# Gated cross-attention plus MoE kernel: reordering of the sync queue's loads and stores, and moving of buffer-release waits between engines

A Trainium2 kernel in raw Bass, reviewed for correctness before it was run.

## The reference

~~~python
import numpy as np
import jax
import jax.numpy as jnp
def _softmax(x, axis=-1):
    return jax.nn.softmax(x, axis=axis)
def _gelu(x):
    return jax.nn.gelu(x, approximate=True)
def _silu(x):
    return jax.nn.silu(x)
def _sigmoid(x):
    return jax.nn.sigmoid(x)
def _layernorm(x, axis=-1, eps=1e-05):
    m = jnp.mean(x, axis=axis, keepdims=True)
    v = jnp.var(x, axis=axis, keepdims=True)
    return (x - m) / jnp.sqrt(v + eps)
def _scatter_add(tgt, idx, src, axis=0):
    return tgt.at[idx].add(src)
def _segment_sum(src, seg, n):
    return jax.ops.segment_sum(src, seg, n)
kernel_name = 'mk_flamingo_gated_d1_seqx_r8_c86733'
def setup_inputs(seed: int=0):
    np.random.seed(seed)
    _w = jnp.asarray
    def _rec_inputs():
        import jax
        import jax.numpy as jnp
        _rk = jax.random.key(seed)
        x = -0.0003929 + 0.9999 * jax.random.normal(jax.random.fold_in(_rk, 1), (32, 56, 128), jnp.float32)
        _lenS = 56 - jax.random.randint(jax.random.fold_in(_rk, 7), (32,), 0, max(1, 56 // 4) + 1, jnp.int32)
        _lenS2 = 1500 - jax.random.randint(jax.random.fold_in(_rk, 8), (32,), 0, max(1, 1500 // 4) + 1, jnp.int32)
        _ctx_768P = jax.random.normal(jax.random.fold_in(_rk, 11), (32, 16, 96), jnp.float32)
        _ctx_768c = jax.random.dirichlet(jax.random.fold_in(_rk, 511), 0.3 * jnp.ones((16,), jnp.float32), (32, 1500))
        _ctx_768t = jnp.einsum('bsk,bkd->bsd', _ctx_768c, _ctx_768P)
        _ctx_768t = _ctx_768t * jax.lax.rsqrt(jnp.mean(jnp.square(_ctx_768t)) + 1e-12) * 0.953939
        ctx_768 = 2.09791e-05 + 1.00001 * (_ctx_768t + 0.3 * jax.random.normal(jax.random.fold_in(_rk, 611), (32, 1500, 96), jnp.float32))
        _g = jax.random.normal(jax.random.fold_in(_rk, 9001), (2, 1), jnp.float32)
        _g = jnp.sign(_g) * jnp.maximum(jnp.abs(_g), 1.0) + (_g == 0) * 1.0
        g_xattn = _g[0]
        g_ffn = _g[1]
        return (x, ctx_768, g_xattn, g_ffn)
    x, ctx_768, g_xattn, g_ffn = _rec_inputs()
    def _L0_xattn_setup():
        import jax, jax.numpy as jnp
        import numpy as np
        QUERY_DIM = 128
        KEY_DIM = 96
        NUM_HEADS = 16
        HEAD_DIM = QUERY_DIM // NUM_HEADS
        SCALE = HEAD_DIM ** (-0.5)
        key = jax.random.key(seed)
        ks = jax.random.split(key, 11)
        B, Nq, Nk = (4, 512, 128)
        s_q = QUERY_DIM ** (-0.5)
        s_k = KEY_DIM ** (-0.5)
        return {'query': jax.random.normal(ks[0], (B, Nq, QUERY_DIM), jnp.float32), 'key': jax.random.normal(ks[1], (B, Nk, KEY_DIM), jnp.float32), 'value': jax.random.normal(ks[2], (B, Nk, KEY_DIM), jnp.float32), 'Wq': jax.random.normal(ks[3], (QUERY_DIM, QUERY_DIM), jnp.float32) * s_q, 'bq': jnp.zeros((QUERY_DIM,), jnp.float32), 'Wk': jax.random.normal(ks[4], (KEY_DIM, QUERY_DIM), jnp.float32) * s_k, 'bk': jnp.zeros((QUERY_DIM,), jnp.float32), 'Wv': jax.random.normal(ks[5], (KEY_DIM, QUERY_DIM), jnp.float32) * s_k, 'bv': jnp.zeros((QUERY_DIM,), jnp.float32), 'Wo': jax.random.normal(ks[6], (QUERY_DIM, QUERY_DIM), jnp.float32) * s_q, 'bo': jnp.zeros((QUERY_DIM,), jnp.float32)}
    _L0_xattn_all = _L0_xattn_setup()
    _L0_xattn_in = {k: v for k, v in _L0_xattn_all.items() if k in ('Wq', 'bq', 'Wk', 'bk', 'Wv', 'bv', 'Wo', 'bo')}
    del _L0_xattn_all
    def _L0_ffn_setup():
        import jax, jax.numpy as jnp
        import numpy as np
        B, T, D, H, E, K = (2, 256, 128, 512, 8, 2)
        EPS = 1e-12
        def moe_forward(x, Wg, bg, W1, b1, W2, b2):
            gates = jax.nn.softmax(x @ Wg + bg, axis=-1)
            _, top_idx = jax.lax.top_k(gates, K)
            mask = jax.nn.one_hot(top_idx, E, dtype=gates.dtype).sum(axis=-2)
            g = gates * mask
            g = g / jnp.maximum(jnp.sum(jnp.abs(g), axis=-1, keepdims=True), EPS)
            h = jnp.einsum('btd,edh->bteh', x, W1) + b1[None, None]
            h = jax.nn.gelu(h, approximate=False)
            eo = jnp.einsum('bteh,ehd->bted', h, W2) + b2[None, None]
            return jnp.einsum('bte,bted->btd', g, eo)
        key = jax.random.key(seed)
        ks = jax.random.split(key, 8)
        s_d = 1.0 / np.sqrt(D)
        s_h = 1.0 / np.sqrt(H)
        return {'x': jax.random.normal(ks[0], (B, T, D), dtype=jnp.float32), 'Wg': jax.random.uniform(ks[1], (D, E), jnp.float32, -s_d, s_d), 'bg': jax.random.uniform(ks[2], (E,), jnp.float32, -s_d, s_d), 'W1': jax.random.uniform(ks[3], (E, D, H), jnp.float32, -s_d, s_d), 'b1': jax.random.uniform(ks[4], (E, H), jnp.float32, -s_d, s_d), 'W2': jax.random.uniform(ks[5], (E, H, D), jnp.float32, -s_h, s_h), 'b2': jax.random.uniform(ks[6], (E, D), jnp.float32, -s_h, s_h)}
    _L0_ffn_all = _L0_ffn_setup()
    _L0_ffn_in = {k: v for k, v in _L0_ffn_all.items() if k in ('Wg', 'bg', 'W1', 'b1', 'W2', 'b2')}
    del _L0_ffn_all
    return {'x': x, 'ctx_768': ctx_768, 'g_xattn': g_xattn, 'g_ffn': g_ffn, 'L0_xattn_Wq': _L0_xattn_in['Wq'], 'L0_xattn_bq': _L0_xattn_in['bq'], 'L0_xattn_Wk': _L0_xattn_in['Wk'], 'L0_xattn_bk': _L0_xattn_in['bk'], 'L0_xattn_Wv': _L0_xattn_in['Wv'], 'L0_xattn_bv': _L0_xattn_in['bv'], 'L0_xattn_Wo': _L0_xattn_in['Wo'], 'L0_xattn_bo': _L0_xattn_in['bo'], 'L0_ffn_Wg': _L0_ffn_in['Wg'], 'L0_ffn_bg': _L0_ffn_in['bg'], 'L0_ffn_W1': _L0_ffn_in['W1'], 'L0_ffn_b1': _L0_ffn_in['b1'], 'L0_ffn_W2': _L0_ffn_in['W2'], 'L0_ffn_b2': _L0_ffn_in['b2']}
def reference(x, ctx_768, g_xattn, g_ffn, L0_xattn_Wq, L0_xattn_bq, L0_xattn_Wk, L0_xattn_bk, L0_xattn_Wv, L0_xattn_bv, L0_xattn_Wo, L0_xattn_bo, L0_ffn_Wg, L0_ffn_bg, L0_ffn_W1, L0_ffn_b1, L0_ffn_W2, L0_ffn_b2):
    import jax
    import jax.numpy as jnp
    def _L0_xattn_ref(query, key, value, Wq, bq, Wk, bk, Wv, bv, Wo, bo):
        import jax, jax.numpy as jnp
        import numpy as np
        QUERY_DIM = 128
        KEY_DIM = 96
        NUM_HEADS = 16
        HEAD_DIM = QUERY_DIM // NUM_HEADS
        SCALE = HEAD_DIM ** (-0.5)
        B, Nq, _ = query.shape
        Nk = key.shape[1]
        q = (query @ Wq + bq).reshape(B, Nq, NUM_HEADS, HEAD_DIM).transpose(0, 2, 1, 3)
        k = (key @ Wk + bk).reshape(B, Nk, NUM_HEADS, HEAD_DIM).transpose(0, 2, 1, 3)
        v = (value @ Wv + bv).reshape(B, Nk, NUM_HEADS, HEAD_DIM).transpose(0, 2, 1, 3)
        attn = jnp.einsum('bhqd,bhkd->bhqk', q, k) * SCALE
        attn = jax.nn.softmax(attn, axis=-1)
        out = jnp.einsum('bhqk,bhkd->bhqd', attn, v)
        out = out.transpose(0, 2, 1, 3).reshape(B, Nq, QUERY_DIM)
        return out @ Wo + bo
    def _L0_ffn_ref(x, Wg, bg, W1, b1, W2, b2):
        import jax, jax.numpy as jnp
        import numpy as np
        B, T, D, H, E, K = (2, 256, 128, 512, 8, 2)
        EPS = 1e-12
        def moe_forward(x, Wg, bg, W1, b1, W2, b2):
            gates = jax.nn.softmax(x @ Wg + bg, axis=-1)
            _, top_idx = jax.lax.top_k(gates, K)
            mask = jax.nn.one_hot(top_idx, E, dtype=gates.dtype).sum(axis=-2)
            g = gates * mask
            g = g / jnp.maximum(jnp.sum(jnp.abs(g), axis=-1, keepdims=True), EPS)
            h = jnp.einsum('btd,edh->bteh', x, W1) + b1[None, None]
            h = jax.nn.gelu(h, approximate=False)
            eo = jnp.einsum('bteh,ehd->bted', h, W2) + b2[None, None]
            return jnp.einsum('bte,bted->btd', g, eo)
        return moe_forward(x, Wg, bg, W1, b1, W2, b2)
    x = x + jnp.tanh(g_xattn[0]) * _L0_xattn_ref(_layernorm(x, axis=-1), ctx_768, ctx_768, L0_xattn_Wq, L0_xattn_bq, L0_xattn_Wk, L0_xattn_bk, L0_xattn_Wv, L0_xattn_bv, L0_xattn_Wo, L0_xattn_bo)
    x = x + jnp.tanh(g_ffn[0]) * _L0_ffn_ref(_layernorm(x, axis=-1), L0_ffn_Wg, L0_ffn_bg, L0_ffn_W1, L0_ffn_b1, L0_ffn_W2, L0_ffn_b2)
    return x
_drawn_inputs = setup_inputs
def setup_inputs(seed=0):
    import zlib
    import numpy as np
    out = dict(_drawn_inputs(seed))
    spreads = {'L0_xattn_bq': (0.0, 0.319),
     'L0_xattn_bk': (0.0, 0.8),
     'L0_xattn_bv': (0.0, 0.1),
     'L0_xattn_bo': (0.0, 0.1)}
    factors = {'L0_ffn_b1': 4.862, 'L0_ffn_b2': 3.496}
    for name, (base, spread) in spreads.items():
        noise = np.random.default_rng([zlib.crc32(name.encode()), seed]).standard_normal(out[name].shape)
        drawn = base * np.exp(spread * noise) if base else spread * noise
        out[name] = jnp.asarray(drawn.astype(out[name].dtype))
    for name, factor in factors.items():
        out[name] = (out[name] * factor).astype(out[name].dtype)
    return out
~~~

## The kernel before

This version passed the check below.

Parts that the change does not touch are left out, as marked.

~~~python
from contextlib import ExitStack
import concourse.bass as bass
from concourse import mybir
F32 = mybir.dt.float32
F32R = mybir.dt.float32r
ALU = mybir.AluOpType
ACT = mybir.ActivationFunctionType
AX_X = mybir.AxisListType.X
P = 128
def gated_xattn_moe(nc, x, ctx, g_xattn, g_ffn, Wq, bq, Wk, bk, Wv, bv, Wo, bo,
                    Wg, bg, W1, b1, W2, b2, out):
    B, NQ, D = x.shape
    _, NK, KD = ctx.shape
    HEADS = 16
    HD = D // HEADS
    SCALE = float(HD) ** -0.5
    LN_EPS, GATE_EPS = 1e-5, 1e-12
    KT = 12
    KP = NK // KT
    HQ = HEADS * NQ
    HALF = HQ // 2
    CR = KD + 2
    GT = 4
    NG = KT // GT
    MT = HQ // P
    MC = 3
    CK = NK // MC
    PAIRS = HEADS // 2
    PQ = 2 * NQ
    VW = 32
    J, R = 4, 2
    TOK = B * NQ
    TT = TOK // P
    NE, HID = W1.shape[0], W1.shape[2]
    SL = HID // P
    CH = TOK // HALF
    TOP = 2
    GATE_STEPS = 19
    SMALL = 15
    assert KT * KP == NK and MT * P == HQ and TT * P == TOK and CH * HALF == TOK
    assert MC * CK == NK and D == P and NQ % TT == 0
    with ExitStack() as stack:
        def sb(name, shape, dt=F32):
            return stack.enter_context(nc.sbuf_tensor(name, shape, dt))
        def psum(name, shape):
            return stack.enter_context(nc.psum_tensor(name, shape, F32))
        def sem(name):
            return stack.enter_context(nc.semaphore(name))
        x1_dram = nc.dram_tensor("x1_scratch", [TOK, D], F32, kind="Internal").ap()
# ... lines 50 to 131 left out
        x_res_loaded = [sem(f"x_res_loaded{k}") for k in range(2)]
        x1_stored = [sem(f"x1_stored{k}") for k in range(2)]
        x1_loaded = sem("x1_loaded")
        out_stored = sem("out_stored")
# ... lines 136 to 176 left out
        x2_h_ready = sem("x2_h_ready")
        x2_l_ready = sem("x2_l_ready")
        logits_done = sem("logits_done")
        gate_step = sem("gate_step")
        gates_transposed = sem("gates_transposed")
        gates_copied = sem("gates_copied")
        hidden_done = sem("hidden_done")
        gelu_done = sem("gelu_done")
        spread_done = sem("spread_done")
        gated_done = sem("gated_done")
        summed = sem("summed")
        sum_copied = sem("sum_copied")
        y_transposed = sem("y_transposed")
        y_ready = sem("y_ready")
        ctx_v = ctx.rearrange("b (p t) c -> b p t c", t=KT)
        x_tok = x.rearrange("b q d -> (b q) d").rearrange("(p t) d -> p t d", t=TT)
        x1_b = x1_dram.rearrange("(b q) d -> b q d", q=NQ)
        x1_tok = x1_dram.rearrange("(p t) d -> p t d", t=TT)
        out_tok = out.rearrange("b q d -> (b q) d").rearrange("(p t) d -> p t d", t=TT)
        def row(v):
            return v.rearrange("(a n) -> a n", a=1)
        def spread(v, shape):
            return v.to_broadcast(shape)
        def batches(engine, main):
            main(0, 0, True, False)
            with engine.Fori(0, (B - 2) // 2) as i:
                main(2 * i + 1, 1, False, False)
                main(2 * i + 2, 0, False, False)
            main(B - 1, 1, False, True)
        block = stack.enter_context(nc.Block())
        @block.sync
        def _(sp):
            sp.dma_start(tok[:], x_tok).then_inc(tok_loaded, 16)
            for b in range(2):
                sp.dma_start(nat[b][:, :, 1:1 + KD], ctx_v[b]).then_inc(nat_loaded[b], 16)
                sp.dma_start(x_res[b][:], x[b]).then_inc(x_res_loaded[b], 16)
            def load(b, k):
                sp.wait_ge(ctx_transposed, NG * b - NG)
                sp.dma_start(nat[k][:, :, 1:1 + KD], ctx_v[b]).then_inc(nat_loaded[k], 16)
                sp.wait_ge(x_bo_ready, b - 1)
                sp.dma_start(x_res[k][:], x[b]).then_inc(x_res_loaded[k], 16)
            def store(b, k):
                sp.wait_ge(x1_ready, b + 1)
                sp.dma_start(x1_b[b], x1[k][:]).then_inc(x1_stored[k], 16)
            load(2, 0)
            load(3, 1)
            with sp.Fori(0, (B - 4) // 2) as i:
                for k in range(2):
                    load(2 * i + 4 + k, k)
                    store(2 * i + k, k)
            for e in range(NE):
                if e >= 2:
                    sp.wait_ge(w1_split, e - 1)
                sp.dma_start(w1[e % 2][:], W1[e]).then_inc(w1_loaded[e % 2], 16)
            sp.dma_start(w2[:], W2.rearrange("e (s p) d -> p (e s) d", p=P)).then_inc(w2_loaded, 16)
            for b in range(B - 4, B):
                store(b, b % 2)
            for k in range(2):
                sp.wait_ge(x1_stored[k], 16 * (B // 2))
            sp.dma_start(tok[:], x1_tok).then_inc(x1_loaded, 16)
            for n in range(4):
                sp.wait_ge(y_ready, n + 1)
                tiles = slice(4 * n, min(4 * n + 4, TT))
                sp.dma_start(out_tok[:, tiles], y_sb[:, tiles]).then_inc(out_stored, 16)
            sp.wait_ge(out_stored, 64)
        @block.gpsimd
        def _(pool):
            for k in range(2):
                for c in (0, CR - 1):
                    last = nc.gpsimd.memset(nat[k][:, :, c:c + 1], 1.0)
                last.then_inc(frames_ready, 1)
            nc.gpsimd.memset(ident[:], 0.0)
            nc.gpsimd.memset(head_mask[:], 1.0)
            nc.gpsimd.memset(lower[:], 1.0)
            nc.gpsimd.memset(pick_f[:], 0.0).then_inc(frames_ready, 1)
            pool.wait_ge(frames_ready, 3)
            nc.gpsimd.affine_select(out=ident[:], in_=ident[:], compare_op=ALU.not_equal, fill=1.0,
                                    base=0, pattern=[[-1, P]], channel_multiplier=1).then_inc(consts_ready, 1)
            nc.gpsimd.affine_select(out=head_mask[:], in_=head_mask[:], compare_op=ALU.is_ge, fill=0.0,
                                    base=0, pattern=[[-HD, HEADS]], channel_multiplier=1).then_inc(consts_ready, 1)
            pool.wait_ge(consts_ready, 2)
            nc.gpsimd.affine_select(out=head_mask[:], in_=head_mask[:], compare_op=ALU.is_ge, fill=0.0,
                                    base=HD - 1, pattern=[[HD, HEADS]], channel_multiplier=-1).then_inc(consts_ready, 1)
            nc.gpsimd.affine_select(out=lower[:], in_=lower[:], compare_op=ALU.is_gt, fill=0.0,
                                    base=0, pattern=[[1, NE], [-1, NE]], channel_multiplier=0).then_inc(consts_ready, 1)
            nc.gpsimd.affine_select(out=pick_f[:], in_=pick_f[:], compare_op=ALU.not_equal, fill=1.0,
                                    base=0, pattern=[[-1, NE], [0, P]], channel_multiplier=1).then_inc(consts_ready, 1)
            pool.wait_ge(consts_ready, 5)
            nc.gpsimd.affine_select(out=pick_f[:], in_=pick_f[:], compare_op=ALU.not_equal, fill=1.0,
                                    base=-NE, pattern=[[-1, NE], [0, P]], channel_multiplier=1).then_inc(consts_ready, 1)
            pool.wait_ge(consts_ready, 6)
            nc.gpsimd.memset(val[0][:, :, :, HD * 2:VW], 1.0)
            nc.gpsimd.memset(val[1][:, :, :, HD * 2:VW], 1.0).then_inc(frames_ready, 1)
            pool.wait_ge(q_copied, CH)
            pool.wait_ge(bo_ready, 1)
            def diagonal(b, k, first, last):
                if not first:
                    pool.wait_ge(q_folded, 2 * b)
                nc.gpsimd.tensor_tensor(
                    out=q_diag[:],
                    in0=qT_all[:, bass.ds(b * NQ, NQ)].rearrange("p (a q) -> p a q", a=1).to_broadcast([P, HEADS, NQ]),
                    in1=head_mask[:].rearrange("p (h a) -> p h a", a=1).to_broadcast([P, HEADS, NQ]),
                    op=ALU.mult).then_inc(q_diag_ready, 1)
                pool.wait_ge(x_res_loaded[k], 16 * (b // 2) + 16 if isinstance(b, int) else 8 * (b - k) + 16)
                if not (first or isinstance(b, int) and b < 2):
                    pool.wait_ge(x1_ready, b - 1)
                nc.gpsimd.tensor_tensor(out=x_bo[k][:], in0=x_res[k][:], in1=bo_gated[:],
                                        op=ALU.add).then_inc(x_bo_ready, 1)
            diagonal(0, 0, True, False)
            diagonal(1, 1, False, False)
            with pool.Fori(0, (B - 2) // 2) as i:
                for k in range(2):
                    diagonal(2 * i + 2 + k, k, False, False)
            for e in range(NE):
                pool.wait_ge(w1_loaded[e % 2], 16 * (e // 2) + 16)
                nc.gpsimd.tensor_copy(w1_h[:, e], w1[e % 2][:]).then_inc(w1_h_ready, 1)
                pool.wait_ge(w1_h_ready, e + 1)
                nc.gpsimd.tensor_tensor(out=w1_l[:, e], in0=w1[e % 2][:], in1=w1_h[:, e].bitcast(F32),
                                        op=ALU.subtract).then_inc(w1_split, 1)
        @block.scalar
        def _(act):
            act.dma_start(gate_in[:, 0:1], row(g_xattn).to_broadcast([P, 1])).then_inc(small_loaded, 16)
            act.dma_start(gate_in[:, 1:2], row(g_ffn).to_broadcast([P, 1])).then_inc(small_loaded, 16)
            act.dma_start(wq[:], Wq).then_inc(small_loaded, 16)
            act.dma_start(bq_c[:], bq.rearrange("(p a) -> p a", a=1)).then_inc(small_loaded, 16)
            act.dma_start(wk_rows[1:1 + KD, :], Wk).then_inc(small_loaded, 16)
            act.dma_start(wk_rows[CR - 1:CR, :], row(bk)).then_inc(small_loaded, 16)
            act.dma_start(wv_rows[1:1 + KD, :], Wv).then_inc(small_loaded, 16)
            act.dma_start(wv_rows[CR - 1:CR, :], row(bv)).then_inc(small_loaded, 16)
            act.dma_start(bo_b[:], row(bo).to_broadcast([NQ, D])).then_inc(small_loaded, 16)
            act.dma_start(wo[:], Wo).then_inc(small_loaded, 16)
            act.dma_start(wg[:], Wg).then_inc(small_loaded, 16)
            act.dma_start(bg_b[:], row(bg).to_broadcast([P, NE])).then_inc(small_loaded, 16)
            act.dma_start(b1_rows[:], b1.rearrange("e (s p) -> (e s) p", p=P)).then_inc(small_loaded, 16)
            act.dma_start(b2_r[0:NE, :], b2).then_inc(small_loaded, 16)
            act.dma_start(b2_r[NE:2 * NE, :], b2).then_inc(small_loaded, 16)
            act.wait_ge(small_loaded, SMALL * 16)
            def norm_act(n):
                act.wait_ge(ln_step, 8 * n + 3)
                nc.scalar.activation(squares, tok_c[:], ACT.Square).then_inc(ln_act, 1)
                act.wait_ge(ln_step, 8 * n + 5)
                nc.scalar.activation(ln_std[:], ln_var[:], ACT.Sqrt).then_inc(ln_act, 1)
            norm_act(0)
            nc.scalar.activation(gate_tanh[:], gate_in[:], ACT.Tanh).then_inc(tanh_ready, 1)
            act.wait_ge(wk_transposed, 1)
            nc.scalar.activation(b1_c[:], misc_ps[:, P:P + NE * SL], ACT.Copy)
            nc.scalar.activation(wk_fold[:], misc_ps[:, 0:CR], ACT.Copy).then_inc(wk_copied, 1)
            xnT_tok = xnT[:].rearrange("f (p t) -> f t p", t=TT)
            for n in range(4):
# ... lines 326 to 352 left out
            for n in range(2):
                q_high(0, 0, n)
            def main(b, k, first, last):
                for t in range(KT):
                    act.wait_ge(scored, KT * b + t + 1)
                    if not (first and t < 2):
                        act.wait_ge(pv_done, KT * b + t - 1)
                    nc.scalar.activation(prob[t % 2][:].rearrange("p (n q) -> p n q", n=2),
                                         scores_ps[0:KP, t % 2, :, 0:HALF], ACT.Exp,
                                         scale=SCALE).then_inc(exp_done, 1)
                    if t == 0 and not first:
                        finish_acc(b - 1)
                    if t == 0 and not last:
                        ctx_high(b + 1, 1 - k, 0)
                        ctx_high(b + 1, 1 - k, 1)
                    if t == 1 and not last:
                        ctx_high(b + 1, 1 - k, 2)
                    if t in (2, 3) and not last:
                        q_high(b + 1, 1 - k, t - 2)
                    if t == 3 and not first:
                        finish_heads(b - 1)
            batches(act, main)
# ... lines 375 to 384 left out
            with act.Fori(0, CH) as n:
                for u in range(NE * SL):
# ... lines 387 to 389 left out
                    nc.scalar.activation(gelu[:, u % 3, :], scores_ps[:, (u % 4) // 2, u % 2, 0:HALF], ACT.Gelu,
                                         bias=b1_c[:, u:u + 1]).then_inc(gelu_done, 1)
                act.wait_ge(summed, 32 * n + 32)
                nc.scalar.activation(xnT[:, bass.ds(n * HALF, HALF)], pv_ps[:, 0:HALF],
                                     ACT.Copy).then_inc(sum_copied, 1)
        @block.vector
        def _(dve):
# ... lines 397 to 440 left out
                dve.wait_ge(q_h_ready, 2 * b + n + 1)
                nc.vector.tensor_tensor(q_l[k][:, n * HALF:(n + 1) * HALF], prep_ps[0:CR, 1 - n, 0:HALF],
                                        q_h[k][:, n * HALF:(n + 1) * HALF].bitcast(F32),
                                        ALU.subtract).then_inc(q_l_ready, 1)
            def values(b, k, g):
                dve.wait_ge(val_done, NG * b + g + 1)
                nc.vector.tensor_copy(val[k][:, GT * g:GT * g + GT, :, 0:2 * HD],
                                      misc_ps[0:KP, :].rearrange("k (t p d) -> k t p d", t=GT, d=2 * HD)
                                      ).then_inc(val_copied, 1)
            def reduce_tile(b, j):
                for c in range(MC):
                    n = MC * j + c
                    dve.wait_ge(max_scored, MT * MC * b + n + 1)
                    nc.vector.reduce_max(part_max[:, j, c:c + 1], prep_ps[:, (n + 1) % 2, 0:CK],
                                         AX_X).then_inc(max_reduced, 1)
            def negate_max(b):
                dve.wait_ge(max_reduced, MT * MC * (b + 1))
                nc.vector.tensor_reduce(neg_max[:], part_max[:], AX_X, ALU.max, negate=True).then_inc(neg_max_ready, 1)
            def copy_row(b, k):
                dve.wait_ge(max_row_done, b + 1)
                nc.vector.tensor_copy(q_h[k][0:1, 0:512], prep_ps[0:1, 0, :]).then_inc(max_row_copied, 1)
                nc.vector.tensor_copy(q_h[k][0:1, 512:HQ], prep_ps[0:1, 1, 0:HQ - 512]).then_inc(max_row_copied, 1)
            def normalise(b):
                v = misc_ps[0:NQ, :].rearrange("q (r a j w) -> q r a j w", r=R, a=2, j=J)
                dve.wait_ge(acc_transposed, b + 1)
                nc.vector.reciprocal(den_inv[:].rearrange("q (n a) -> q n a", a=1),
                                     misc_ps[0:NQ, :].rearrange("q (n w) -> q n w", w=VW)[:, :, 2 * HD:2 * HD + 1]
                                     ).then_inc(den_ready, 1)
                dve.wait_ge(den_ready, b + 1)
                for a in range(2):
                    for r in range(R):
                        o = heads[:].rearrange("q (r j a d) -> q r a j d", r=R, j=J, a=2)[:, r, a]
                        d = den_inv[:].rearrange("q (r a j w) -> q r a j w", r=R, a=2, w=1)[:, r, a]
                        ins = nc.vector.tensor_tensor(o, v[:, r, a, :, HD * a:HD * a + HD],
                                                      d.to_broadcast([NQ, J, HD]), ALU.mult)
                ins.then_inc(heads_ready, 1)
            def residual(b, k, first):
                dve.wait_ge(projected, b + 1)
                dve.wait_ge(x_bo_ready, b + 1)
                if not first:
                    dve.wait_ge(x1_stored[k], 16 * (b // 2) if isinstance(b, int) else 8 * (b - k))
                nc.vector.scalar_tensor_tensor(out=x1[k][:], in0=misc_ps[0:NQ, 0:D], scalar=gate_tanh[0:NQ, 0:1],
                                               in1=x_bo[k][:], op0=ALU.mult, op1=ALU.add).then_inc(x1_ready, 1)
            for g in range(NG):
                ctx_low(0, 0, g)
            for n in range(2):
                q_low(0, 0, n)
            for j in range(MT):
                if j < NG:
                    values(0, 0, j)
                reduce_tile(0, j)
            negate_max(0)
            copy_row(0, 0)
            def main(b, k, first, last):
                for t in range(KT):
                    if not last:
                        c, m = b + 1, 1 - k
                        if t == 0:
                            ctx_low(c, m, 0)
                            ctx_low(c, m, 1)
                        if t == 1:
                            ctx_low(c, m, 2)
                        if t in (2, 3):
                            q_low(c, m, t - 2)
                        if 4 <= t <= 10:
                            reduce_tile(c, t - 4)
                    if not first:
                        if t == 2:
                            normalise(b - 1)
                        if t == 4:
                            residual(b - 1, 1 - k, isinstance(b, int) and b < 3)
                    if not last and 5 <= t <= 7:
                        values(c, m, t - 5)
                if not last:
                    negate_max(b + 1)
                    copy_row(b + 1, 1 - k)
            batches(dve, main)
            normalise(B - 1)
            residual(B - 1, 1, False)
            dve.wait_ge(x1_loaded, 16)
            norm(1)
            for n in range(4):
                dve.wait_ge(x2_h_ready, n + 1)
                w = min(4, TT - 4 * n) * P
                nc.vector.tensor_tensor(x2_l[:, 512 * n:512 * n + w], scores_ps[:, n // 2, n % 2, 0:w],
                                        x2_h[:, 512 * n:512 * n + w].bitcast(F32), ALU.subtract).then_inc(x2_l_ready, 1)
            steps = [0]
            def step(ins):
                steps[0] += 1
                ins.then_inc(gate_step, 1)
                dve.wait_ge(gate_step, steps[0])
            def over_experts(v):
                return v.rearrange("p (t a) -> p t a", a=1).to_broadcast([P, TT, NE])
            dve.wait_ge(logits_done, 1)
            step(nc.vector.tensor_tensor(logit[:], misc_ps[:, 0:TT * NE].rearrange("p (t e) -> p t e", e=NE),
                                         bg_b[:].rearrange("p (a e) -> p a e", a=1).to_broadcast([P, TT, NE]),
                                         ALU.add))
            step(nc.vector.reduce_max(lmax[:], logit[:], AX_X))
            step(nc.vector.tensor_tensor(logit[:], logit[:], over_experts(lmax[:]), ALU.subtract))
            dve.wait_ge(ln_act, 5)
            step(nc.vector.reduce_sum(lsum[:], lexp[:], AX_X))
            step(nc.vector.reciprocal(lmax[:], lsum[:]))
            step(nc.vector.tensor_tensor(gates[:], lexp[:], over_experts(lmax[:]), ALU.mult))
            other = gates[:].rearrange("p t (a f) -> p t a f", a=1).to_broadcast([P, TT, NE, NE])
            mine = gates[:].rearrange("p t (e a) -> p t e a", a=1).to_broadcast([P, TT, NE, NE])
            gt = cmp_gt.rearrange("p t (e f) -> p t e f", f=NE)
            eq = cmp_eq.rearrange("p t (e f) -> p t e f", f=NE)
            step(nc.vector.tensor_tensor(gt, other, mine, ALU.is_gt))
            step(nc.vector.tensor_tensor(eq, other, mine, ALU.is_equal))
            step(nc.vector.tensor_tensor(cmp_eq, cmp_eq,
                                         lower[:].rearrange("p e f -> p (e f)").rearrange("p (a n) -> p a n", a=1).to_broadcast([P, TT, NE * NE]),
                                         ALU.mult))
            step(nc.vector.tensor_tensor(cmp_gt, cmp_gt, cmp_eq, ALU.add))
            step(nc.vector.reduce_sum(rank[:], gt, AX_X))
            step(nc.vector.tensor_scalar(rank[:], rank[:], TOP - 0.5, None, ALU.is_lt))
# ... lines 556 to 568 left out
            with dve.Fori(0, CH) as n:
                for u in range(NE * SL):
                    dve.wait_ge(gelu_done, 32 * n + u + 1)
                    if u % SL == 0:
                        dve.wait_ge(spread_done, NE * n + u // SL + 1)
# ... lines 574 to 586 left out
        def _(pe):
            mm = nc.tensor.matmul
            def transpose_tokens(n0):
                for n in range(4):
                    w = min(4, TT - 4 * n)
                    pe.wait_ge(ln_step, 8 * n0 + (7 if n < 2 else 8))
                    for t in range(4 * n, 4 * n + w):
                        last = nc.tensor.transpose(scores_ps[:, n // 2, n % 2, (t % 4) * P:(t % 4 + 1) * P],
# ... lines 595 to 604 left out
            for n in range(CH):
                mm(scores_ps[:, n // 2, n % 2, 0:HALF], wq[:], xnT[:, n * HALF:(n + 1) * HALF],
                   start=True, stop=True).then_inc(q_projected, 1)
            pe.wait_ge(wk_copied, 1)
            pe.wait_ge(weights_split, 8)
            pe.wait_ge(frames_ready, 4)
            def ctx_transpose(b, k, g, first):
                if g == 0:
                    pe.wait_ge(nat_loaded[k], 16 * (b // 2) + 16 if isinstance(b, int) else 8 * (b - k) + 16)
                    if not first:
                        pe.wait_ge(max_row_copied, 2 * b)
                if g == 2:
# ... lines 617 to 621 left out
            def fold_queries(b, n):
# ... lines 623 to 625 left out
                mm(prep_ps[0:CR, 1 - n, 0:HALF], wk_fold[:],
                   q_diag[:].rearrange("p h q -> p (h q)")[:, n * HALF:(n + 1) * HALF],
                   start=True, stop=True).then_inc(q_folded, 1)
            def make_values(b, k, g):
                if g == 0:
                    pe.wait_ge(x1_ready, b - 1) if not (isinstance(b, int) and b < 2) else None
                else:
                    pe.wait_ge(val_copied, NG * b + g)
                for t in range(GT):
                    o = misc_ps[0:KP, t * D:(t + 1) * D]
                    mm(o, ctx_h[k][:, GT * g + t, :], wv_h[:], start=True, stop=False)
                    mm(o, ctx_h[k][:, GT * g + t, :], wv_l[:], start=False, stop=False)
                    last = mm(o, ctx_l[k][:, GT * g + t, :], wv_h[:], start=False, stop=True)
                last.then_inc(val_done, 1)
            def max_tile(b, k, j):
                for c in range(MC):
                    n = MC * j + c
                    if n < 2:
                        pe.wait_ge(q_l_ready, 2 * b + n + 1)
                        if n == 0:
                            pe.wait_ge(q_h_ready, 2 * b + 2)
                    else:
                        pe.wait_ge(max_reduced, MT * MC * b + n - 1)
                    mm(prep_ps[:, (n + 1) % 2, 0:CK], q_h[k][:, j * P:(j + 1) * P],
                       ctx_h[k][:].rearrange("c t p -> c (t p)")[:, c * CK:(c + 1) * CK],
                       start=True, stop=True).then_inc(max_scored, 1)
            def max_row(b):
                pe.wait_ge(neg_max_ready, b + 1)
# ... lines 654 to 656 left out
                last.then_inc(max_row_done, 1)
            def score_tile(b, k, t, first):
                if t == 0:
                    pe.wait_ge(max_row_copied, 2 * b + 2)
                    pe.wait_ge(q_l_ready, 2 * b + 2)
                if not (first and t < 2):
                    pe.wait_ge(exp_done, KT * b + t - 1)
                for n in range(2):
                    o = scores_ps[0:KP, t % 2, n, 0:HALF]
                    cols = slice(n * HALF, (n + 1) * HALF)
                    mm(o, ctx_h[k][:, t, :], q_h[k][:, cols], start=True, stop=False)
                    mm(o, ctx_h[k][:, t, :], q_l[k][:, cols], start=False, stop=False)
                    last = mm(o, ctx_l[k][:, t, :], q_h[k][:, cols], start=False, stop=True)
                last.then_inc(scored, 1)
            def value_tile(b, k, t, first):
                pe.wait_ge(exp_done, KT * b + t + 1)
                if t == 0:
                    pe.wait_ge(val_copied, NG * b + NG)
                    if not first:
                        pe.wait_ge(acc_copied, b)
                for r in range(R):
                    for j in range(J):
                        p = J * r + j
                        last = mm(pv_ps[VW * j:VW * j + VW, r * PQ:(r + 1) * PQ], val[k][:, t, p, :],
                                  prob[t % 2][:, p * PQ:(p + 1) * PQ], start=(t == 0 and r == 0), stop=(t == KT - 1),
                                  skip_group_check=True)
                last.then_inc(pv_done, 1)
            def await_acc(b, last_batch):
                pe.wait_ge(acc_copied, b + 1)
                if last_batch:
                    pe.wait_ge(x1_ready, b)
                else:
                    pe.wait_ge(val_copied, NG * b + NG + NG)
            def transpose_acc(b):
# ... lines 691 to 697 left out
            def project(b):
                pe.wait_ge(headsT_copied, b + 1)
                mm(misc_ps[0:NQ, 0:D], headsT[:], wo[:], start=True, stop=True).then_inc(projected, 1)
            for g in range(NG):
                ctx_transpose(0, 0, g, True)
            for n in range(2):
                fold_queries(0, n)
# ... lines 705 to 708 left out
            max_row(0)
            def main(b, k, first, last):
                c, m = b + 1, 1 - k
                for t in range(KT):
                    if t == 0 and not first:
                        value_tile(b - 1, m, KT - 1, False)
                    score_tile(b, k, t, first)
                    if t == 2 and not first:
                        await_acc(b - 1, False)
                    if t == 3 and not first:
                        pe.wait_ge(heads_ready, b)
                    if not last:
                        if t == 0:
                            ctx_transpose(c, m, 0, False)
                            ctx_transpose(c, m, 1, False)
                        if t == 1:
                            ctx_transpose(c, m, 2, False)
                        if t in (2, 3):
                            fold_queries(c, t - 2)
                        if 4 <= t <= 10:
                            max_tile(c, m, t - 4)
                    if not first:
                        if t == 2:
                            transpose_acc(b - 1)
                        if t == 3:
                            transpose_heads(b - 1)
                        if t == 4:
                            project(b - 1)
                    if not last:
                        if 5 <= t <= 7:
                            make_values(c, m, t - 5)
                        if t == KT - 1:
                            max_row(c)
                    if t >= 1:
                        value_tile(b, k, t - 1, first)
            batches(pe, main)
            value_tile(B - 1, 1, KT - 1, False)
            await_acc(B - 1, True)
            transpose_acc(B - 1)
            pe.wait_ge(heads_ready, B)
# ... lines 749 to 752 left out
            for t in range(TT):
                pe.wait_ge(x2_l_ready, t // 4 + 1)
                o = misc_ps[:, t * NE:(t + 1) * NE]
                mm(o, x2_h[:, t * P:(t + 1) * P], wg_h[:], start=True, stop=False)
                mm(o, x2_h[:, t * P:(t + 1) * P], wg_l[:], start=False, stop=False)
                last = mm(o, x2_l[:, t * P:(t + 1) * P], wg_h[:], start=False, stop=True)
            last.then_inc(logits_done, 1)
            pe.wait_ge(gate_step, GATE_STEPS)
            for n in range(4):
                if n >= 2:
                    pe.wait_ge(gates_copied, n - 1)
                w = min(4, TT - 4 * n)
                for t in range(4 * n, 4 * n + w):
                    last = nc.tensor.transpose(prep_ps[0:2 * NE, n % 2, (t % 4) * P:(t % 4 + 1) * P],
                                               gate_hl[:, t, :].bitcast(F32), ident[:])
                last.then_inc(gates_transposed, 1)
            pe.wait_ge(gates_copied, 4)
            pe.wait_ge(w1_split, NE)
            pe.wait_ge(w2_loaded, 16)
            with pe.Fori(0, CH) as n:
                tokens = bass.ds(n * HALF, HALF)
                def hidden(u):
                    e, s = u // SL, u % SL
                    o = scores_ps[:, (u % 4) // 2, u % 2, 0:HALF]
                    wh = w1_h[:, e, s * P:(s + 1) * P]
                    mm(o, wh, x2_h[:, tokens], start=True, stop=False)
                    mm(o, wh, x2_l[:, tokens], start=False, stop=False)
                    mm(o, w1_l[:, e, s * P:(s + 1) * P], x2_h[:, tokens], start=False, stop=True
                       ).then_inc(hidden_done, 1)
                def accumulate(u):
                    mm(pv_ps[:, 0:HALF], w2[:, u, :], gated[:, u % 3, :], start=False, stop=(u == NE * SL - 1)
                       ).then_inc(summed, 1)
                for u in range(NE * SL):
                    if u >= 4:
                        pe.wait_ge(gelu_done, 32 * n + u - 3)
                    if u % SL == 0 and u >= 2 * SL:
                        pe.wait_ge(gated_done, 32 * n + u - SL)
                    if u == 2:
                        pe.wait_ge(sum_copied, n)
                    hidden(u)
                    if u % SL == 0:
                        e = u // SL
                        mm(prep_ps[:, e % 2, 0:HALF], expert_pick[:, e, :], gT2[:, tokens],
                           start=True, stop=True).then_inc(spread_done, 1)
                    if u == 2:
                        mm(pv_ps[:, 0:HALF], b2_h[:], gT2[:, tokens], start=True, stop=False)
                        mm(pv_ps[:, 0:HALF], b2_l[:], gT2[:, tokens], start=False, stop=False)
                    if u >= 2:
                        pe.wait_ge(gated_done, 32 * n + u - 1)
                        accumulate(u - 2)
                for u in (NE * SL - 2, NE * SL - 1):
                    pe.wait_ge(gated_done, 32 * n + u + 1)
                    accumulate(u)
            pe.wait_ge(sum_copied, CH)
            for n in range(4):
                w = min(4, TT - 4 * n)
                for t in range(4 * n, 4 * n + w):
                    last = nc.tensor.transpose(scores_ps[:, n // 2, n % 2, (t % 4) * P:(t % 4 + 1) * P],
                                               xnT[:, t * P:(t + 1) * P], ident[:])
                last.then_inc(y_transposed, 1)
_INS = ['x', 'ctx_768', 'g_xattn', 'g_ffn', 'L0_xattn_Wq', 'L0_xattn_bq', 'L0_xattn_Wk', 'L0_xattn_bk',
        'L0_xattn_Wv', 'L0_xattn_bv', 'L0_xattn_Wo', 'L0_xattn_bo', 'L0_ffn_Wg', 'L0_ffn_bg', 'L0_ffn_W1',
        'L0_ffn_b1', 'L0_ffn_W2', 'L0_ffn_b2']
_OUT = ((32, 56, 128), 'float32')
def kernel(**inputs):
    import numpy as _np
    import concourse.bacc as _bacc
    from concourse import mybir as _mybir
    from concourse.bass_utils import run_bass_kernel_spmd as _run
    nc = _bacc.Bacc("TRN2", target_bir_lowering=False, num_devices=1)
    arrays, args = {}, []
    for name in _INS:
        a = _np.ascontiguousarray(inputs[name])
        arrays[f"in_{name}_dram"] = a
        args.append(nc.dram_tensor(f"in_{name}_dram", a.shape, _mybir.dt.from_np(a.dtype), kind="ExternalInput").ap())
    shape, dtype = _OUT
    out = nc.dram_tensor("out_0_dram", shape, _mybir.dt.from_np(_np.dtype(dtype)), kind="ExternalOutput").ap()
# ... lines 830 to 833 left out
~~~

## The change

The change takes semaphore waits off the busy engines. The wait for the store of an `x1` slot moves from the vector engine's `residual` to GpSimd's `diagonal`, so the vector engine gets it through `x_bo_ready`. To suit that, the sync queue splits `load` into `load_ctx` and `load_x`, places each store between them, and issues the stores of batches B-4 and B-3 before the expert weights. In the expert loop, TensorE releases the sum bank on the first Gelu of the trip instead of on `sum_copied`.

~~~diff
--- before.py
+++ after.py
@@ -209,28 +209,33 @@
             sp.dma_start(tok[:], x_tok).then_inc(tok_loaded, 16)
             for b in range(2):
                 sp.dma_start(nat[b][:, :, 1:1 + KD], ctx_v[b]).then_inc(nat_loaded[b], 16)
                 sp.dma_start(x_res[b][:], x[b]).then_inc(x_res_loaded[b], 16)
-            def load(b, k):
+            def load_ctx(b, k):
                 sp.wait_ge(ctx_transposed, NG * b - NG)
                 sp.dma_start(nat[k][:, :, 1:1 + KD], ctx_v[b]).then_inc(nat_loaded[k], 16)
+            def load_x(b, k):
                 sp.wait_ge(x_bo_ready, b - 1)
                 sp.dma_start(x_res[k][:], x[b]).then_inc(x_res_loaded[k], 16)
             def store(b, k):
                 sp.wait_ge(x1_ready, b + 1)
                 sp.dma_start(x1_b[b], x1[k][:]).then_inc(x1_stored[k], 16)
-            load(2, 0)
-            load(3, 1)
+            for b in (2, 3):
+                load_ctx(b, b % 2)
+                load_x(b, b % 2)
             with sp.Fori(0, (B - 4) // 2) as i:
                 for k in range(2):
-                    load(2 * i + 4 + k, k)
+                    load_ctx(2 * i + 4 + k, k)
                     store(2 * i + k, k)
+                    load_x(2 * i + 4 + k, k)
+            store(B - 4, 0)
+            store(B - 3, 1)
             for e in range(NE):
                 if e >= 2:
                     sp.wait_ge(w1_split, e - 1)
                 sp.dma_start(w1[e % 2][:], W1[e]).then_inc(w1_loaded[e % 2], 16)
             sp.dma_start(w2[:], W2.rearrange("e (s p) d -> p (e s) d", p=P)).then_inc(w2_loaded, 16)
-            for b in range(B - 4, B):
+            for b in range(B - 2, B):
                 store(b, b % 2)
             for k in range(2):
                 sp.wait_ge(x1_stored[k], 16 * (B // 2))
             sp.dma_start(tok[:], x1_tok).then_inc(x1_loaded, 16)
@@ -268,9 +273,9 @@
             nc.gpsimd.memset(val[0][:, :, :, HD * 2:VW], 1.0)
             nc.gpsimd.memset(val[1][:, :, :, HD * 2:VW], 1.0).then_inc(frames_ready, 1)
             pool.wait_ge(q_copied, CH)
             pool.wait_ge(bo_ready, 1)
-            def diagonal(b, k, first, last):
+            def diagonal(b, k, first):
                 if not first:
                     pool.wait_ge(q_folded, 2 * b)
                 nc.gpsimd.tensor_tensor(
                     out=q_diag[:],
@@ -279,15 +284,16 @@
                     op=ALU.mult).then_inc(q_diag_ready, 1)
                 pool.wait_ge(x_res_loaded[k], 16 * (b // 2) + 16 if isinstance(b, int) else 8 * (b - k) + 16)
                 if not (first or isinstance(b, int) and b < 2):
                     pool.wait_ge(x1_ready, b - 1)
+                    pool.wait_ge(x1_stored[k], 8 * (b - k))
                 nc.gpsimd.tensor_tensor(out=x_bo[k][:], in0=x_res[k][:], in1=bo_gated[:],
                                         op=ALU.add).then_inc(x_bo_ready, 1)
-            diagonal(0, 0, True, False)
-            diagonal(1, 1, False, False)
+            diagonal(0, 0, True)
+            diagonal(1, 1, False)
             with pool.Fori(0, (B - 2) // 2) as i:
                 for k in range(2):
-                    diagonal(2 * i + 2 + k, k, False, False)
+                    diagonal(2 * i + 2 + k, k, False)
             for e in range(NE):
                 pool.wait_ge(w1_loaded[e % 2], 16 * (e // 2) + 16)
                 nc.gpsimd.tensor_copy(w1_h[:, e], w1[e % 2][:]).then_inc(w1_h_ready, 1)
                 pool.wait_ge(w1_h_ready, e + 1)
@@ -473,13 +479,11 @@
                         d = den_inv[:].rearrange("q (r a j w) -> q r a j w", r=R, a=2, w=1)[:, r, a]
                         ins = nc.vector.tensor_tensor(o, v[:, r, a, :, HD * a:HD * a + HD],
                                                       d.to_broadcast([NQ, J, HD]), ALU.mult)
                 ins.then_inc(heads_ready, 1)
-            def residual(b, k, first):
+            def residual(b, k):
                 dve.wait_ge(projected, b + 1)
                 dve.wait_ge(x_bo_ready, b + 1)
-                if not first:
-                    dve.wait_ge(x1_stored[k], 16 * (b // 2) if isinstance(b, int) else 8 * (b - k))
                 nc.vector.scalar_tensor_tensor(out=x1[k][:], in0=misc_ps[0:NQ, 0:D], scalar=gate_tanh[0:NQ, 0:1],
                                                in1=x_bo[k][:], op0=ALU.mult, op1=ALU.add).then_inc(x1_ready, 1)
             for g in range(NG):
                 ctx_low(0, 0, g)
@@ -507,17 +511,17 @@
                     if not first:
                         if t == 2:
                             normalise(b - 1)
                         if t == 4:
-                            residual(b - 1, 1 - k, isinstance(b, int) and b < 3)
+                            residual(b - 1, 1 - k)
                     if not last and 5 <= t <= 7:
                         values(c, m, t - 5)
                 if not last:
                     negate_max(b + 1)
                     copy_row(b + 1, 1 - k)
             batches(dve, main)
             normalise(B - 1)
-            residual(B - 1, 1, False)
+            residual(B - 1, 1)
             dve.wait_ge(x1_loaded, 16)
             norm(1)
             for n in range(4):
                 dve.wait_ge(x2_h_ready, n + 1)
@@ -787,9 +791,9 @@
                         pe.wait_ge(gelu_done, 32 * n + u - 3)
                     if u % SL == 0 and u >= 2 * SL:
                         pe.wait_ge(gated_done, 32 * n + u - SL)
                     if u == 2:
-                        pe.wait_ge(sum_copied, n)
+                        pe.wait_ge(gelu_done, 32 * n + 1)
                     hidden(u)
                     if u % SL == 0:
                         e = u // SL
                         mm(prep_ps[:, e % 2, 0:HALF], expert_pick[:, e, :], gT2[:, tokens],
~~~

## The check

The check is the build for the chip, then a run in the instruction-level simulator with its race detector on. The run must end, and the outputs must be finite and agree with the reference within bounds. The ways it can end:

A. it passes
B. a data race: two accesses to the same memory (SBUF, PSUM or DRAM) that nothing orders, a PSUM bank conflict among them
C. a semaphore race: a wait that different increments can meet, or an increment or clear that is not ordered with a wait and can change what the wait sees
D. deadlock or hang: instructions wait on each other for ever, whether the build finds the cycle, the simulator stops, or the run times out
E. NaN or inf turns up in an output or on the way
F. wrong values: finite, but they differ from the reference by more than the check allows
G. a read of memory that was never written or still holds another tile's data, or an access out of bounds
H. the build refuses the kernel: no space, an operand or instruction that the hardware rules do not allow, or a check of the builder such as low-precision accumulation
I. the chip stops the program with an error

## The review, before the run

Constants: B=32, NG=3, NE*SL=32, HALF=448, CH=4.

**Cycle between the sync queue and GpSimd (highest risk).** `x_bo(b)` now waits for `x1_stored[k] >= 8 * (b - k)`, which means store(b-2) has landed. Under the old queue order this would hang: `load(b+2)` waits for `x_bo_ready >= b+1` ahead of store(b-2). In the new order, the slot that loads b+2 runs `load_ctx(b+2)`, store(b-2), `load_x(b+2)`.
- `load_ctx(b+2)` needs `ctx_transposed >= 3(b+1)`, which TensorE reaches in main(b-1) at t=0 and t=1.
- store(b-2) needs `x1_ready >= b-1`, which is residual(b-2) in main(b-1) at t=4.
- The preceding `load_x(b+1)` needs `x_bo(b-1)`, which needs only store(b-3).

Nothing in that chain needs `x_bo(b)` or `q_diag(b+1)`. `q_diag(b)`, used at t=2 of main(b-1), precedes `x_bo(b)` in `diagonal` and follows `x_bo(b-1)`, which is released by residual(b-3) in main(b-2). Every edge points backward.

**First trips.** `x_bo(0)` and `x_bo(1)` skip the new wait. `x_bo(2)` needs 16 on `x1_stored[0]`, so store(0). That store comes after `load_ctx(4)`, with `ctx_transposed >= 9` reached in main(1), and after `load_x(3)`, with `x_bo_ready >= 2`. Both are reachable.

**Last trips.** The sync loop stores batches 0 to 27. `x_bo(30)` and `x_bo(31)` each wait for 8*30 = 240 = 15 stores, the last being 28 and 29. `store(B - 4, 0)` and `store(B - 3, 1)` now precede the W1 loads. Left after them, they would hang: W1[2] needs `w1_split`, which GpSimd gives only after diagonal(31). Stores 30 and 31 follow, and the final wait of 256 matches 16 stores per slot.

**x1 slot reuse.** residual(b) overwrites `x1[k]`, which store(b-2) reads. The order is store(b-2), `x1_stored`, GpSimd wait, x_bo add, `x_bo_ready >= b+1`, residual. In the loop b = 2i+2+k, so the threshold is 16i+16 for both k, which is i+1 stores. This is the old threshold.

**Semaphores shared by DMAs.** store(b) is issued after `x1_ready >= b+1`, hence after GpSimd saw store(b-2) complete. Two stores on one `x1_stored[k]` are never in flight together. `load_x(b+2)` still follows `x_bo(b)`, so `x_res_loaded` and `x_res` are safe. `nat` keeps its `ctx_transposed` guard. `x_bo[k]` keeps `x1_ready >= b-1`.

**Expert loop, pv_ps (least trusted).** The b2 matmul with `start=True` overwrites the bank that ScalarE read for trip n-1. TensorE now waits `gelu_done >= 32n+1`. On ScalarE the sum copy of trip n-1 precedes the first Gelu of trip n, and each trip adds exactly 32, so that count can only come from a Gelu after the copy. The Trainium skill's PSUM page describes ScalarE as strict FIFO with engine-attached increments firing on completion. The passing code already depends on this: the `b1_c` copy from `misc_ps` has no increment of its own and is covered by `wk_copied` before TensorE reuses those columns.

This wait cannot plausibly block. Gelu 0 needs hidden(0), issued at u=0, and the previous sum copy, whose 32 `summed` increments were issued in the preceding trip. Its wait lines are not shown. Still, only hidden(2) and the b2 matmuls lie between the new wait and the existing gated wait for u=0, which already needs that Gelu.

**Other checks.**
- For n=0, the attention use of `pv_ps` ends under `await_acc`, which is unchanged.
- W1 DMAs move only later, so any aliasing gets safer.
- All callers of `diagonal` and `residual` match the new signatures.
- Arithmetic, shapes and dtypes are untouched.

Chances: A 93%, B 2.5%, C 1%, D 2%, E 0.2%, F 0.5%, G 0.3%, H 0.4%, I 0.1%.

Forecast: A

## The result

The version passed the check.

## An earlier try

An earlier version of this change deadlocked:

~~~text
DeadlockException: Deadlock detected!
simulate(): machine quiescent with 13 timeline(s) still parked — deadlock:
  core 0 I-1133: parked on SemWait { wait: SyncWait { sync_type: semaphore, id: 131, ant_name: Some("q_h_ready"), wait_mode: sem_ge_reg, wait_value: None, wait_reg: Some("DVE_tmp_1130") }, receive_overhead_ns: 7 }
  core 0 I-1135: parked on DeviceAcquire { device: Engine { engine: DVE, component: WAIT_STAGE }, role: OTHER, parts: DeviceParts { mask: 65535, mode: 0 } }
  core 0 I-1137: parked on DeviceAcquire { device: Engine { engine: DVE, component: WAIT_STAGE }, role: OTHER, parts: DeviceParts { mask: 65535, mode: 0 } }
  core 0 I-1138: parked on DeviceAcquire { device: Engine { engine: DVE, component: WAIT_STAGE }, role: OTHER, parts: DeviceParts { mask: 65535, mode: 0 } }
  core 0 I-1139: parked on DeviceAcquire { device: Engine { engine: DVE, component: WAIT_STAGE }, role: OTHER, parts: DeviceParts { mask: 65535, mode: 0 } }
  core 0 I-1140: parked on DeviceAcquire { device: Engine { engine: DVE, component: WAIT_STAGE }, role: OTHER, parts: DeviceParts { mask: 65535, mode: 0 } }
[cut]
~~~

From that version to this one:

~~~diff
--- before.py
+++ after.py
@@ -204,38 +204,43 @@
                 main(2 * i + 2, 0, False, False)
             main(B - 1, 1, False, True)
         block = stack.enter_context(nc.Block())
         @block.sync
         def _(sp):
             sp.dma_start(tok[:], x_tok).then_inc(tok_loaded, 16)
             for b in range(2):
                 sp.dma_start(nat[b][:, :, 1:1 + KD], ctx_v[b]).then_inc(nat_loaded[b], 16)
                 sp.dma_start(x_res[b][:], x[b]).then_inc(x_res_loaded[b], 16)
-            def load(b, k):
+            def load_ctx(b, k):
                 sp.wait_ge(ctx_transposed, NG * b - NG)
                 sp.dma_start(nat[k][:, :, 1:1 + KD], ctx_v[b]).then_inc(nat_loaded[k], 16)
+            def load_x(b, k):
                 sp.wait_ge(x_bo_ready, b - 1)
                 sp.dma_start(x_res[k][:], x[b]).then_inc(x_res_loaded[k], 16)
             def store(b, k):
                 sp.wait_ge(x1_ready, b + 1)
                 sp.dma_start(x1_b[b], x1[k][:]).then_inc(x1_stored[k], 16)
-            load(2, 0)
-            load(3, 1)
+            for b in (2, 3):
+                load_ctx(b, b % 2)
+                load_x(b, b % 2)
             with sp.Fori(0, (B - 4) // 2) as i:
                 for k in range(2):
-                    load(2 * i + 4 + k, k)
+                    load_ctx(2 * i + 4 + k, k)
                     store(2 * i + k, k)
+                    load_x(2 * i + 4 + k, k)
+            store(B - 4, 0)
+            store(B - 3, 1)
             for e in range(NE):
                 if e >= 2:
                     sp.wait_ge(w1_split, e - 1)
                 sp.dma_start(w1[e % 2][:], W1[e]).then_inc(w1_loaded[e % 2], 16)
             sp.dma_start(w2[:], W2.rearrange("e (s p) d -> p (e s) d", p=P)).then_inc(w2_loaded, 16)
-            for b in range(B - 4, B):
+            for b in range(B - 2, B):
                 store(b, b % 2)
             for k in range(2):
                 sp.wait_ge(x1_stored[k], 16 * (B // 2))
             sp.dma_start(tok[:], x1_tok).then_inc(x1_loaded, 16)
             for n in range(4):
                 sp.wait_ge(y_ready, n + 1)
                 tiles = slice(4 * n, min(4 * n + 4, TT))
                 sp.dma_start(out_tok[:, tiles], y_sb[:, tiles]).then_inc(out_stored, 16)
             sp.wait_ge(out_stored, 64)
~~~

## Why

**The sync queue against GpSimd.** The earlier try decides this place. It had the same GpSimd wait, `pool.wait_ge(x1_stored[k], 8 * (b - k))`, and differs from the passing version only in the sync queue.

In its first loop trip the queue issued `load(4, 0)` and then `store(0, 0)`. The load contained `sp.wait_ge(x_bo_ready, b - 1)`, which is 3 for b=4, so that wait stood ahead of the store. On GpSimd, `diagonal(2)` waits for `x1_stored[0] >= 16` ahead of the add that gives the third `x_bo_ready`. The sync queue waited for GpSimd, and GpSimd waited for a store still behind the sync queue's own wait.

The printed dump fits this. VectorE is parked on `q_h_ready` with a register threshold, so inside its loop. With GpSimd stopped in `diagonal(2)`, `q_diag` for batch 3 is never made, and `q_low(3)` lacks its input. The dump is cut and gives no wait value, so the trip comes from this count.

The passing version issues `load_ctx(2 * i + 4 + k, k)`, `store(2 * i + k, k)`, `load_x(2 * i + 4 + k, k)`. For b=2:
- store(0) needs residual(0), in main(1) at t=4;
- that point needs `q_diag(2)`, which precedes the new wait in `diagonal(2)`;
- `load_x(4)` comes after store(0), so it can wait for `x_bo(2)`.

The same holds for every b: what store(b-2) needs lies before the wait in `diagonal(b)`.

**The tail.** The loop runs 14 trips and stores batches 0 to 27, 14 per slot, or 224. `diagonal(30)` and `diagonal(31)` each need 240. `store(B - 4, 0)` and `store(B - 3, 1)` supply the fifteenth store before the W1 loads. Left after them, W1[2] would wait for `w1_split >= 1`, which GpSimd gives only after `diagonal(31)`, and the stores would never be issued. The earlier try had this second cycle too, but stopped before reaching it. Splitting the loads without moving these stores: not run.

**x1 reuse.** VectorE no longer waits for the store itself. The order runs store(b-2), `x1_stored`, the GpSimd wait, the add, `x_bo_ready`, then residual(b) through `dve.wait_ge(x_bo_ready, b + 1)`. The threshold in trip i is 16i+16 for both slots, the value the removed VectorE wait had. store(b) follows residual(b), so two stores of one slot are never in flight together and 16 per store counts exactly. Without either the GpSimd or the VectorE wait, residual(b) could overwrite `x1[k]` while it is being stored (not run).

**The sum bank.** The b2 matmul with `start=True` overwrites what ScalarE copied out of `pv_ps` in the trip before. The wait is now `pe.wait_ge(gelu_done, 32 * n + 1)`. Each trip gives 32 Gelu increments, so 32n+1 can only come from a Gelu after that copy in ScalarE's program. A threshold of 32n would be met by the last Gelu before the copy and would let the matmul in early (not run). The wait cannot block itself: Gelu 0 needs hidden(0), issued at u=0, and the earlier copy needs only `summed` increments already issued.

**Not settled.** The step from the deadlocked version to this one splits the loads and moves two stores at once, so no run separates the two cycles. No run removes the sum-bank wait or the GpSimd wait alone. ScalarE lines 387-389 are not printed; the pass shows only that they do not block.

## On a chip

No chip run is shown. The new sum-bank wait takes a Gelu's increment as proof that the preceding copy has finished reading `pv_ps`; the Trainium skill's PSUM page supports this with strict FIFO on ScalarE and engine-attached increments on completion, but also says that a TensorE write meeting a ScalarE read in one bank and quadrant raises an error, and that near the edge of the overlap a reader can get wrong data without one, so an overlap could show there as an error or only as wrong values. Whether the moved waits save time is shown by nothing here.

## The review in hindsight

The forecast was right. The deciding step was to place the new GpSimd wait against the sync queue's program order: "Under the old queue order this would hang: `load(b+2)` waits for `x_bo_ready >= b+1` ahead of store(b-2)." The earlier try has exactly that order with that wait, and it deadlocked.

The review then followed each thing store(b-2) needs back to a point before the wait in `diagonal(b)`, which shows that the split removes the cycle. It did the same at the end of the loop, where the count of 240 against the loop's stores explains why two stores had to move ahead of the W1 loads.

It called the sum bank the least trusted place. The pass agrees with its argument that the count 32n+1 can only come from a Gelu after the copy, though no run tests that wait alone. The other closed suspicions, such as slot thresholds and one store in flight per semaphore, hold when counted again.

## What to carry to other kernels

When a wait moves to another engine, list what that engine produces after the wait and look for a queue that waits for it ahead of the instruction the wait depends on; here one load before one store made the cycle. Count the last trips separately: instructions after a loop may stand behind a wait that needs the very work they would release. When a count of one operation stands in for another, check that the threshold can only be reached after the operation it stands in for has finished.
